# A change to a kernel

A Trainium2 kernel in raw Bass. Each change is traced through the code before it is run; then its result is given, and at the end why.

## The inputs

From the reference program:

~~~python
kernel_name = 'mk_flamingo_gated_d1_seqx_r4_f24a72'
~~~

The reference program's inputs, by name, type and shape:

~~~text
x: float32 [32, 128, 512]
ctx_1024: float32 [32, 128, 256]
fside_BxSx2_0: float32 [32, 128, 2]
g_xattn: float32 [1]
g_ffn: float32 [1]
L0_xattn_Wq: float32 [512, 512]
L0_xattn_Wkv: float32 [256, 1024]
L0_xattn_Wout: float32 [512, 512]
L0_xattn_bout: float32 [512]
L0_ffn_w1: float32 [2048, 512]
L0_ffn_b1: float32 [2048]
L0_ffn_ln_g: float32 [2048]
L0_ffn_ln_b: float32 [2048]
L0_ffn_w2: float32 [512, 2048]
L0_ffn_b2: float32 [512]
~~~

## The kernel

This version passes the check below. Parts that the changes do not touch are left out, as marked.

~~~python
from contextlib import ExitStack
import numpy as np
import concourse.bass as bass
from concourse import mybir
F32 = mybir.dt.float32
F32R = mybir.dt.float32r
BF16 = mybir.dt.bfloat16
F16 = mybir.dt.float16
U32 = mybir.dt.uint32
ALU = mybir.AluOpType
ACT = mybir.ActivationFunctionType
AX_X = mybir.AxisListType.X
AX_XY = mybir.AxisListType.XY
P = 128
# ... lines 15 to 19 left out
F16_BASE = 1536.0
# ... lines 21 to 26 left out
def at_least(eng, sem, value):
    if not (isinstance(value, int) and value <= 0):
        eng.wait_ge(sem, value)
def wait_apart(eng, sem, value, passed):
    eng.wait_ge(sem, value)
    if not isinstance(value, int):
        eng.sem_inc(passed, 1)
class Steps:
    def __init__(self, eng, sem, base):
        self.eng, self.sem, self.count = eng, sem, base
    def then(self, ins, apart=None):
        self.count = self.count + 1
        ins.then_inc(self.sem, 1)
# ... lines 40 to 43 left out
def build(nc, x, ctx_in, pos, g_xattn, g_ffn, Wq, Wkv, Wout, bout, w1, b1, ln_g, ln_b, w2, b2, out):
    NT, S, D = x.shape
    DC = ctx_in.shape[2]
    F = w1.shape[0]
    HD = D // HEADS
    assert S == P and HD == 16 and D == 512
    KD, KC, KF = D // P, DC // P, F // P
    NF = F // 512
    AXES = pos.shape[2]
    HALF = HD // AXES // 2
# ... lines 54 to 57 left out
    with ExitStack() as keep:
        def sb(name, shape, dt=F32):
            return keep.enter_context(nc.sbuf_tensor(name, shape, dt))
        def sem(name):
            return keep.enter_context(nc.semaphore(name))
        identf = sb("identf", [P, P])
        identb = sb("identb", [P, P], BF16)
        identh = sb("identh", [P, P], F16)
# ... lines 66 to 69 left out
        w1T = sb("w1T", [P, KD, F], BF16)
        w2T = sb("w2T", [P, KF, D], BF16)
        Wqh, Wql = sb("Wqh", [P, KD, D], F32R), sb("Wql", [P, KD, D], F32R)
        Wkvh, Wkvl = sb("Wkvh", [P, KC, 2 * D], F32R), sb("Wkvl", [P, KC, 2 * D], F32R)
        Woh, Wol = sb("Woh", [P, KD, D], F32R), sb("Wol", [P, KD, D], F32R)
# ... lines 75 to 87 left out
        with ExitStack() as tmp:
# ... lines 89 to 92 left out
            stage = tb("stage", [P, KF * D])
            tern = tb("tern", [P, KF * D], BF16)
            neg = tb("neg", [P, KF * D], BF16)
# ... lines 96 to 108 left out
            ps_t = [tmp.enter_context(nc.psum_tensor(f"ps_t{n}", [P, 8, P], BF16)) for n in range(4)]
# ... lines 110 to 131 left out
            NB = 4
            groups = [(0, g) for g in range(KF * KD // 8)] + [(1, g) for g in range(KF * KD // 8)]
            with nc.Block() as block:
                @block.sync
                def _(sp):
                    sp.dma_start(stage[:, :].rearrange("p (j d) -> p j d", d=D), w1_v).then_inc(s_stage, 16)
                    for dst, src in ((g_row, ln_g), (b_row, ln_b), (bout_row, bout), (b2_row, b2)):
                        sp.dma_start(dst[:, :], src.partition_broadcast(P)).then_inc(s_small, 16)
                    sp.wait_ge(s_b1z, 1)
                    for n in range(NF):
# ... lines 142 to 150 left out
                    sp.dma_start(stage[:, 0:KD * D].rearrange("p (c n) -> p c n", n=D),
# ... lines 152 to 154 left out
                    sp.dma_start(stage[:, 4096:4096 + KD * D].rearrange("p (c n) -> p c n", n=D),
                                 Wout.rearrange("(c p) n -> p c n", p=P)).then_inc(s_stage, 16)
                @block.gpsimd
                def _(pool):
# ... lines 159 to 166 left out
                def _(dve):
# ... lines 168 to 180 left out
                    dve.wait_ge(s_b1, 16 * NF)
# ... lines 182 to 185 left out
                    step.then(dve.tensor_tensor(b1f[:, :], b1f[:, :], b1h[:, :], ALU.subtract))
# ... lines 187 to 191 left out
                    for j in range(HALF):
                        freq = float(np.float32(ROPE_BASE) ** np.float32(-j / HALF))
                        ins = dve.tensor_scalar(ang[:, :, j::HALF], posT[:, :, :], freq, None, ALU.mult)
                        if j < HALF - 1:
                            ins.then_inc(s_steps, 1)
                            step.count += 1
                    step.then(ins)
                    for shift, dst in ((0.0, red), (float(np.pi / 2), redc)):
# ... lines 200 to 206 left out
                        step.then(dve.tensor_scalar(turn[:, :, :], turn[:, :, :], ROUND, None, ALU.subtract))
                        step.then(dve.scalar_tensor_tensor(dst[:, :, :], turn[:, :, :], -TWO_PI_HI, ang[:, :, :],
                                                           ALU.mult, ALU.add))
                        step.then(dve.scalar_tensor_tensor(dst[:, :, :], turn[:, :, :], -TWO_PI_LO, dst[:, :, :],
                                                           ALU.mult, ALU.add))
                        if shift != 0.0:
                            step.then(dve.tensor_scalar(dst[:, :, :], dst[:, :, :], shift, None, ALU.add))
                        lim = 3.1415925
                        step.then(dve.tensor_scalar(dst[:, :, :], dst[:, :, :], lim, -lim, ALU.min, ALU.max))
                    dve.sem_inc(s_red, 1)
                    def ternary(n):
# ... lines 218 to 224 left out
                        if n:
                            dve.wait_ge(s_wt, KF * KD // 8)
# ... lines 227 to 230 left out
                        step.then(dve.tensor_tensor(tern[:, :], tern[:, :], neg[:, :], ALU.subtract))
# ... lines 232 to 235 left out
                    dve.tensor_reduce(wmax[:, 0:1], stage[:, 0:KD * D], AX_X, ALU.max,
# ... lines 237 to 240 left out
                    for n, (_, hi, lo) in enumerate(mats):
                        dve.wait_ge(s_hi, n + 1)
                        dve.tensor_tensor(lo[:, :, :].rearrange("p c n -> p (c n)"),
                                          stage[:, 2048 * n:2048 * (n + 1)],
                                          hi[:, :, :].rearrange("p c n -> p (c n)").bitcast(F32),
                                          ALU.subtract).then_inc(s_split, 1)
# ... lines 247 to 260 left out
                def _(act):
# ... lines 262 to 268 left out
                    act.activation(b1s[:, :], b1f[:, :], ACT.Copy)
                    for n, (m, g) in enumerate(groups):
                        act.wait_ge(s_wt, n + 1)
                        dst = (w1T[:, g % KD, 1024 * (g // KD):1024 * (g // KD) + 1024] if m == 0
                               else w2T[:, 2 * g:2 * g + 2, :].rearrange("p a n -> p (a n)"))
                        act.activation(dst, ps_t[n % NB][:, :, :].rearrange("p a n -> p (a n)"),
                                       ACT.Copy).then_inc(s_wtc, 1)
                    act.wait_ge(s_stage, 16 * 5)
                    for n, (_, hi, lo) in enumerate(mats):
                        act.activation(hi[:, :, :].rearrange("p c n -> p (c n)"),
                                       stage[:, 2048 * n:2048 * (n + 1)], ACT.Copy).then_inc(s_hi, 1)
                @block.tensor
                def _(pe):
# ... lines 282 to 286 left out
                    for n, (m, g) in enumerate(groups):
# ... lines 288 to 292 left out
                        for b in range(8):
                            if m == 0:
                                blk = tern[:, :].rearrange("p (j d) -> p j d", d=D)[
                                    :, 8 * (g // KD) + b, P * (g % KD):P * (g % KD) + P]
# ... lines 297 to 299 left out
                            ins = pe.transpose(ps_t[n % NB][:, b, :], blk, identb[:, :])
                        ins.then_inc(s_wt, 1)
# ... lines 302 to 310 left out
        xTh, xTl = sb("xTh", [P, KD, P], F32R), sb("xTl", [P, KD, P], F32R)
# ... lines 312 to 315 left out
        halves = [sb(f"halves{n}", [P, HEADS, 4, HD], F16) for n in range(2)]
        LO = (1, 2)
        QT = sb("QT", [P, PAIRS, P], F16)
        KT = sb("KT", [P, PAIRS, P], F16)
# ... lines 320 to 323 left out
        mT = sb("mT", [P, P], BF16)
# ... lines 325 to 328 left out
        aTh, aTl = sb("aTh", [P, KD, P], F32R), sb("aTl", [P, KD, P], F32R)
# ... lines 330 to 335 left out
        r3T = sb("r3T", [P, P], F32R)
        xqT = sb("xqT", [P, KD, P], BF16)
        xb2 = [sb(f"xb2_{n}", [P, D]) for n in range(2)]
        hid = [sb(f"hid{n}", [P, F]) for n in range(2)]
        sc_c = {n: sb(f"scc_{n}", [P, 1]) for n in ("sum", "neg_mu", "var", "rstd", "ms", "rms", "clip", "scale",
                                                "mul", "dq")}
        sums = sb("sums", [P, 4])
        amax3, ssq3 = sb("amax3", [P, 2]), sb("ssq3", [P, 2])
        zqT = sb("zqT", [P, KF, P], BF16)
        y_out = [sb(f"y_out{n}", [P, D]) for n in range(2)]
        bank = [keep.enter_context(nc.psum_tensor(f"bank{n}", [P, 512], F32)) for n in range(8)]
        bS, bO, bR = bank[0:2], bank[2:4], bank[4:8]
# ... lines 348 to 371 left out
        s_vs = sem("s_vs")
# ... lines 373 to 375 left out
        s_mTp = sem("s_mTp")
        s_mT = sem("s_mT")
# ... lines 378 to 385 left out
        s_o = sem("s_o")
        s_x1 = sem("s_x1")
        s_ln2 = sem("s_ln2")
        s_rs2 = sem("s_rs2")
        s_x1n = sem("s_x1n")
# ... lines 391 to 397 stand in the diff
        s_var3 = sem("s_var3")
        s_zg = sem("s_zg")
        s_zs = sem("s_zs")
        s_z = sem("s_z")
        s_amax = sem("s_amax")
        s_ssq = sem("s_ssq")
        s_rs1 = sem("s_rs1")
        s_rstd3, s_rms3 = sem("s_rstd3"), sem("s_rms3")
# ... lines 406 to 412 stand in the diff
        s_hi3 = sem("s_hi3")
        s_dve_passed, s_pool_passed = sem("s_dve_passed"), sem("s_pool_passed")
        STK = 4
        LN_STEPS, TAB_STEPS, NORM_STEPS, RS1_STEPS, RS2_STEPS, Q1_STEPS = 2, 7, 2, 3, 7, 4
        INV_STEPS, RMS3_STEPS, QZ_STEPS = 3, 3, 4
        HF = F // 2
# ... lines 419 to 432 left out
        def loads_done(t, par):
            return 16 * (t // 2 + 1) if isinstance(t, int) else t * 8 + (16 - 8 * par)
        def integers(t, width):
            return t[:, :].bitcast(F16)[:, 0:2 * width:2]
        with nc.Block() as block:
            @block.sync
            def _(sp):
                def body(b, par, on):
                    l, _, _, _, _, e = stages(b)
                    rp = (par + 1) % 2
                    if on[0]:
                        at_least(sp, s_xn, l - 1)
                        at_least(sp, s_xb, l - 1)
                        sp.dma_start(x_in[par][:, :], x[l, :, :]).then_inc(s_x[par], 16)
                        at_least(sp, s_cTp, l - 1)
                        at_least(sp, s_cmax, l - 1)
                        sp.dma_start(c_in[par][:, :], ctx_in[l, :, :]).then_inc(s_c[par], 16)
                    if on[5]:
                        sp.wait_ge(s_out, e + 1)
                        sp.dma_start(out[e, :, :], y_out[rp][:, :]).then_inc(s_store[rp], 16)
# ... lines 453 to 456 left out
            def _(pe):
                def split_terms(dst, hT, lT, Wh, Wl, chunks, cols, signal):
                    terms = [(s, w, c) for s, w in ((hT, Wh), (hT, Wl), (lT, Wh)) for c in range(chunks)]
                    for n, (s, w, c) in enumerate(terms):
                        ins = pe.matmul(dst, s[:, c, :], w[:, c, cols], start=(n == 0),
                                        stop=(n == len(terms) - 1))
                        if n == len(terms) - 1:
                            ins.then_inc(signal, 1)
                        yield
                def some(steps, n):
                    for _ in range(n):
                        if next(steps, 0) == 0:
                            return
                def body(b, par, on):
                    l, r, _, c, d, e = stages(b)
                    rp = (par + 1) % 2
                    ON_L, ON_R, ON_B, ON_C, ON_D, ON_E = on
                    def shifted_chunk(k):
                        if k == 0:
                            pe.wait_ge(s_mT, b + 1)
# ... lines 477 to 479 left out
                        for p in range(4):
                            pair = 4 * (k // 2) + p
                            dst = bS[k % 2][:, P * p:P * p + P]
                            pe.matmul(dst, KT[row:row + 64, pair, :], QT[row:row + 64, pair, :],
                                      start=True, stop=False)
                            ins = pe.matmul(dst, sel[row:row + 64, 4 * k + p:4 * k + p + 1].broadcast_to([64, P]),
                                            mT[row:row + 64, :], start=False, stop=True)
                        ins.then_inc(s_ST, 1)
                    def value_chunk(k):
                        pe.wait_ge(s_exp, b * NCH + k + 1)
                        if k == 0:
                            pe.wait_ge(s_vs, b + 1)
                            at_least(pe, s_x1, b)
                        for p in range(4):
                            head = 8 * (k // 2) + 2 * p + k % 2
                            ins = pe.matmul(bO[k // 4][32 * p:32 * p + 32, P * (k % 4):P * (k % 4) + P],
                                            v_sb[par][:, head, :], probs[k % 2][:, p, :], start=True, stop=True)
                        ins.then_inc(s_PV, 1)
                    def projections():
                        pe.wait_ge(s_xTh, r + 1)
                        pe.wait_ge(s_xTl, r + 1)
                        yield from split_terms(bR[1][:, :], xTh, xTl, Wqh, Wql, KD, slice(0, D), s_q)
# ... lines 502 to 512 stand in the diff
                            pe.transpose(bR[0][:, :].bitcast(F16)[:, P * j:P * j + P],
                                         rows[:, P * j:P * j + P], identh[:, :])
                        pe.wait_ge(s_inv, INV_STEPS * (c + 1))
                        pe.transpose(bR[0][:, 256:256 + P], r3[:, :], identf[:, :]).then_inc(s_xqTp, 1)
# ... lines 517 to 528 stand in the diff
                                ins = pe.matmul(dst[:, :], xqT[:, kc, :], w1T[:, kc, 512 * n:512 * n + 512],
                                                start=False, stop=(kc == KD - 1))
                                if kc == KD - 1:
                                    ins.then_inc(s_h, 1)
                                yield
                    def stack_chunk(n):
# ... lines 535 to 538 left out
                        for m in range(8):
                            pair = 8 * (n % 2) + m
                            src = halves[n // 2][:, 2 * pair:2 * pair + 2, :, :].rearrange("p h s d -> p (h s d)")
                            ins = pe.transpose(bS[n % 2][:, :].bitcast(F16)[:, P * m:P * m + P], src,
                                               identh[:, :])
                        ins.then_inc(s_stk, 1)
                    def score_chunk(k):
# ... lines 546 to 551 left out
                        for p in range(4):
                            pair = 4 * (k // 2) + p
                            ins = pe.matmul(bS[k % 2][:, P * p:P * p + P], QT[row:row + 64, pair, :],
                                            KT[row:row + 64, pair, :], start=True, stop=True)
                        ins.then_inc(s_S, 1)
                    def hidden_rows():
                        pe.wait_ge(s_zq, d + 1)
                        rows = integers(hid[par], F)
                        for half in range(2):
                            if ON_R:
                                pe.wait_ge(s_rope, 2 * r + half + 1)
                            for j in range(8):
                                m = 8 * half + j
# ... lines 565 to 580 stand in the diff
                            yield
                    def out_projection():
                        pe.wait_ge(s_norm, NORM_STEPS * (b + 1))
                        for j in range(KD):
                            ins = pe.transpose(bO[1][:, P * j:P * j + P], attn[:, P * j:P * j + P],
                                               identf[:, :])
                        ins.then_inc(s_aTp, 1)
                        yield
                        pe.wait_ge(s_aTh, b + 1)
# ... lines 590 to 607 stand in the diff
                            for j in range(4):
                                ins = pe.transpose(bO[half][:, P * j:P * j + P],
                                                   oT[:, half, P * j:P * j + P], identf[:, :])
                            ins.then_inc(s_oq, 1)
# ... lines 612 to 638 stand in the diff
                        pe.wait_ge(s_c[par], loads_done(l, par))
# ... lines 640 to 646 stand in the diff
                        ins.then_inc(s_cTp, 1)
                    some(ffn, 99)
                    if ON_R:
                        pe.wait_ge(s_nm, 2 * r + 2)
                        if ON_B:
                            pe.wait_ge(s_aTh, b + 1)
                            pe.wait_ge(s_aTl, b + 1)
                        pe.transpose(bO[1][:, :].bitcast(BF16)[:, 0:P],
                                     nm[:, :, :, :].rearrange("p a b h -> p (a b h)"),
                                     identb[:, :]).then_inc(s_mTp, 1)
                run(pe, body)
            @block.scalar
            def _(act):
# ... lines 660 to 666 stand in the diff
                        act.wait_ge(s_ST, b * NCH + k + 1)
                        at_least(act, s_PV, b * NCH + k - 1)
                        act.activation(probs[k % 2][:, :, :].rearrange("p a n -> p (a n)"), bS[k % 2][:, :],
                                       ACT.Exp, scale=e_scale[par][:, 0:1]).then_inc(s_exp, 1)
                    def values_out(half):
                        act.wait_ge(s_PV, b * NCH + 4 * half + 4)
                        act.activation(oT[:, half, :], bO[half][:, :], ACT.Copy).then_inc(s_oT, 1)
                    def high_half(n):
                        at_least(act, s_zero, 2)
                        act.wait_ge(s_roped, 2 * r + n + 1)
                        act.activation(halves[n][:, :, 0:3:2, :] if n == 0 else halves[n][:, :, 0:2, :],
                                       roped[n][:, :].rearrange("p (h d) -> p h d", d=HD).unsqueeze(2)
                                       .broadcast_to([P, HEADS, 2, HD]), ACT.Copy).then_inc(s_qhi, 1)
                    def stack_out(n):
                        act.wait_ge(s_stk, STK * r + n + 1)
                        act.activation((QT if n < 2 else KT)[:, 0:8, :].rearrange("p c n -> p (c n)"),
# ... lines 683 to 754 stand in the diff
                                       accum_out=sc_c["var"][:, :]).then_inc(s_var3, 1)
                    if ON_R:
                        fetch_table(ACT.Exp)
                    if ON_L:
                        act.wait_ge(s_xTp, l + 1)
                        act.activation(xTh[:, :, :].rearrange("p c n -> p (c n)"), bR[1][:, :],
                                       ACT.Copy).then_inc(s_xTh, 1)
# ... lines 762 to 770 stand in the diff
                for n in range(2):
                    pool.memset(halves[n][:, :, 3, :], 0.0).then_inc(s_zero, 1)
                    pool.memset(v_sb[n][:, :, HD:2 * HD], 1.0).then_inc(s_one, 1)
                def inverse_root(step, dst, src, scale):
                    step.then(pool.tensor_scalar(dst, src, scale, EPS, ALU.mult, ALU.add))
                    step.then(pool.tensor_tensor(dst, dst, neg_half[:, :], ALU.pow))
                def body(b, par, on):
                    l, r, _, c, d, e = stages(b)
                    rp = (par + 1) % 2
                    ON_L, ON_R, ON_B, ON_C, ON_D, ON_E = on
                    def plus_bias(half):
                        cols = slice(HF * half, HF * half + HF)
                        pool.wait_ge(s_zs, d + 1)
                        pool.tensor_tensor(hid[par][:, cols], hid[par][:, cols], b_row[:, cols],
                                           ALU.add).then_inc(s_z, 1)
                    if ON_C:
                        at_least(pool, s_xq, c)
# ... lines 788 to 792 left out
                        at_least(pool, s_aTp, c + 1)
# ... lines 794 to 800 left out
                    if ON_D:
                        pool.wait_ge(s_rstd3, 2 * d + 2)
                        wait_apart(pool, s_zg, d + 1, s_pool_passed)
                        pool.tensor_scalar(hid[par][:, :], hid[par][:, :], sc_c["rstd"][:, 0:1], 1.0, ALU.mult,
                                           ALU.mult).then_inc(s_zs, 1)
                    if ON_R:
# ... lines 807 to 810 left out
                    if ON_C:
# ... lines 812 to 814 left out
                    if ON_D:
                        plus_bias(0)
                    if ON_R:
                        for n in range(2):
                            pool.wait_ge(s_qhi, 2 * r + n + 1)
                            pool.wait_ge(s_roped, 2 * r + n + 1)
                            pool.tensor_tensor(halves[n][:, :, LO[n], :],
                                               roped[n][:, :].rearrange("p (h d) -> p h d", d=HD),
                                               halves[n][:, :, 0, :], ALU.subtract).then_inc(s_qlo, 1)
                    if ON_D:
                        plus_bias(1)
                    if ON_L:
                        at_least(pool, s_xTp, l)
# ... lines 828 to 832 left out
                        wait_apart(pool, s_x[par], loads_done(l, par), s_pool_passed)
                        pool.tensor_scalar(xn[:, :], x_in[par][:, :], neg_mu1[:, 0:1], rs1[:, 0:1], ALU.add,
                                           ALU.mult).then_inc(s_xn, 1)
                    if ON_D:
                        step = Steps(pool, s_rms3, RMS3_STEPS * d)
                        at_least(pool, s_qz, QZ_STEPS * d)
                        pool.wait_ge(s_ssq, 2 * d + 2)
                        step.then(pool.tensor_tensor(sc_c["ms"][:, :], ssq3[:, 0:1], ssq3[:, 1:2], ALU.add),
                                  apart=s_pool_passed)
                        inverse_root(step, sc_c["rms"][:, :], sc_c["ms"][:, :], 1.0 / F)
                    if ON_L:
                        at_least(pool, s_tab, TAB_STEPS * l)
# ... lines 845 to 847 left out
                    if ON_R:
                        pool.wait_ge(s_x[rp], loads_done(r, rp))
                        at_least(pool, s_x1, r - 1)
                        pool.tensor_tensor(xb[rp][:, :], x_in[rp][:, :], bout_row[:, :], ALU.add).then_inc(s_xb, 1)
                    if ON_C:
                        if ON_E:
                            pool.wait_ge(s_out, e + 1)
                        pool.wait_ge(s_x1, c + 1)
                        pool.tensor_tensor(xb2[rp][:, :], x1[:, :], b2_row[:, :], ALU.add).then_inc(s_xb2, 1)
                        pool.wait_ge(s_gelu, c + 1)
                        pool.tensor_tensor(sc_c["neg_mu"][:, :], sc_c["sum"][:, :], neg_inv_f[:, :],
                                           ALU.mult).then_inc(s_mu3, 1)
                        wait_apart(pool, s_var3, c + 1, s_pool_passed)
                        inverse_root(Steps(pool, s_rstd3, 2 * c), sc_c["rstd"][:, :], sc_c["var"][:, :], 1.0 / F)
                run(pool, body)
            @block.vector
            def _(dve):
                def body(b, par, on):
                    l, r, _, c, d, e = stages(b)
                    rp = (par + 1) % 2
                    ON_L, ON_R, ON_B, ON_C, ON_D, ON_E = on
                    def low_part(dst, src_ps, hi, ready, count, signal):
                        dve.wait_ge(ready, count)
                        dve.tensor_tensor(dst[:, :, :].rearrange("p c n -> p (c n)"), src_ps,
                                          hi[:, :, :].rearrange("p c n -> p (c n)").bitcast(F32),
                                          ALU.subtract).then_inc(signal, 1)
                    def rotate(n):
                        src, cs, sn, ready = ((bR[1], cs_q, sn_q, s_q), (bR[2], cs_k, sn_k, s_k))[n]
                        def view(t):
                            return t[:, :].rearrange("p (h f e) -> p h f e", f=NANG, e=2)
                        if n == 0:
                            dve.wait_ge(s_tab, TAB_STEPS * (r + 1))
                            at_least(dve, s_qlo, 2 * r)
                        dve.wait_ge(ready, r + 1)
                        dve.tensor_tensor(view(rope_c[n]), view(src),
                                          cs[:, :].unsqueeze(1).unsqueeze(3).broadcast_to([P, HEADS, NANG, 2]),
                                          ALU.mult)
                        dve.tensor_tensor(view(rope_s[n]), view(src)[:, :, :, ::-1],
                                          sn[:, :, :].unsqueeze(1).broadcast_to([P, HEADS, NANG, 2]),
                                          ALU.mult).then_inc(s_rope, 1)
                    def largest(half):
                        dve.wait_ge(s_z, 2 * d + half + 1)
                        dve.tensor_reduce(amax3[:, half:half + 1], hid[par][:, HF * half:HF * half + HF], AX_X,
                                          ALU.max, apply_absolute_value=True).then_inc(s_amax, 1)
                    def stack_out(n):
# ... lines 893 to 898 stand in the diff
                                          bS[k % 2][:, :].rearrange("p (a n) -> p a n", n=P), AX_X, ALU.max,
                                          negate=True).then_inc(s_max, 1)
                    if ON_D:
# ... lines 902 to 917 stand in the diff
                        dve.wait_ge(s_x1n, c + 1)
                        q1.then(dve.tensor_reduce(sc_b["amax"][:, :], x1n[:, :], AX_X, ALU.max,
                                                  apply_absolute_value=True))
                        dve.wait_ge(s_rs2, RS2_STEPS * (c + 1))
# ... lines 922 to 926 left out
                        dve.tensor_scalar(dq1[rp][:, :], sc_b["clip"][:, :], inv_sw[:, 0:1], 1.0 / QMAX, ALU.mult,
                                          ALU.mult).then_inc(s_inv, 1)
                    if ON_L:
                        ln1 = Steps(dve, s_ln1, l * LN_STEPS)
                        dve.wait_ge(s_x[par], loads_done(l, par))
                        ln1.then(dve.bn_stats(st1[:, :], x_in[par][:, :]), apart=s_dve_passed)
                        dve.bn_aggr(mv1[:, :], st1[:, :]).then_inc(s_ln1, 1)
                    if ON_C:
                        dve.wait_ge(s_inv, INV_STEPS * c + 1)
                        inv.count = INV_STEPS * c + 1
                        inv.then(dve.reciprocal(sc_b["inv_dq"][:, :], dq1[rp][:, :]))
                        r3_v = r3[:, :].rearrange("p (n c) -> p n c", c=32)
                        inv_v = sc_b["inv_dq"][:, :].unsqueeze(1)
                        at_least(dve, s_xqTp, c)
                        dve.tensor_single_scalar(r3_v[:, :, 0:3:2].bitcast(U32),
                                                 inv_v.broadcast_to([P, NF, 2]).bitcast(U32),
                                                 0xFFFFF000, ALU.bitwise_and).then_inc(s_hi3, 1)
                    if ON_L:
                        dve.wait_ge(s_c[par], loads_done(l, par))
                        at_least(dve, s_call, l)
                        dve.tensor_reduce(cmax[:, :], c_in[par][:, :], AX_X, ALU.max,
                                          apply_absolute_value=True).then_inc(s_cmax, 1)
                    if ON_C:
                        dve.wait_ge(s_hi3, c + 1)
                        dve.tensor_tensor(r3_v[:, :, 1], sc_b["inv_dq"][:, :].broadcast_to([P, NF]),
# ... lines 952 to 957 stand in the diff
                        if ON_C:
                            dve.wait_ge(s_xqTp, c + 1)
                        for half in range(2):
                            dve.wait_ge(s_oq, 2 * b + half + 1)
                            ins = dve.reciprocal(rden[:, 16 * half:16 * half + 16],
                                                 bO[half][:, :].rearrange("p (g e) -> p g e", e=32)[:, :, HD])
                        ins.then_inc(s_norm, 1)
                        dve.wait_ge(s_norm, NORM_STEPS * b + 1)
                        for half in range(2):
                            for o in range(2):
                                src = bO[half][:, :].rearrange("p (j o q e) -> p j o q e", j=2, o=2, q=4)[
                                    :, :, o, :, 0:HD]
                                den = rden[:, 16 * half:16 * half + 16].rearrange(
                                    "p (j o q) -> p j o q", j=2, o=2)[:, :, o, :]
                                dst = attn[:, 256 * half:256 * half + 256].rearrange(
                                    "p (j q o d) -> p j q o d", j=2, q=4, o=2)[:, :, :, o, :]
                                ins = dve.tensor_tensor(dst, src, den.unsqueeze(3).broadcast_to([P, 2, 4, HD]),
                                                        ALU.mult)
                        ins.then_inc(s_norm, 1)
                    if ON_R:
                        stack_out(3)
                    if ON_D:
                        largest(1)
                    if ON_R:
                        maximum(0)
                        maximum(1)
                    if ON_D:
# ... lines 985 to 987 left out
                        step.then(dve.tensor_scalar(sc_c["clip"][:, :], amax3[:, 0:1], amax3[:, 1:2],
                                                    sc_c["rms"][:, 0:1], ALU.max, ALU.mult))
                        step.then(dve.tensor_scalar(sc_c["clip"][:, :], sc_c["clip"][:, :], CLIP, None, ALU.max))
                        step.then(dve.reciprocal(sc_c["scale"][:, :], sc_c["clip"][:, :]))
                        step.then(dve.tensor_scalar(sc_c["mul"][:, :], sc_c["scale"][:, :], QMAX,
                                                    sc_c["rms"][:, 0:1], ALU.mult, ALU.mult))
                        dve.tensor_scalar(sc_c["dq"][:, :], sc_c["clip"][:, :], dq2_row[:, 0:1], 1.0 / QMAX,
                                          ALU.mult, ALU.mult).then_inc(s_dq2, 1)
                        dve.wait_ge(s_ssq, 2 * d + 2)
                        dve.tensor_scalar(hid[par][:, :], hid[par][:, :], sc_c["mul"][:, 0:1], ROUND_F16,
                                          ALU.mult, ALU.add).then_inc(s_zq, 1)
                    if ON_R:
                        maximum(2)
                    if ON_B:
                        low_part(aTl, bO[1][:, :], aTh, s_aTh, b + 1, s_aTl)
# ... lines 1003 to 1007 left out
                                                       0x7F800000, ALU.bitwise_and)
                        yield dve.tensor_tensor(cpow[:, :], cpow[:, :], wk_pow[:, :], ALU.mult)
                        yield dve.reciprocal(crec[:, :], cpow[:, :])
                    steps = table_steps() if ON_L else iter(())
                    for k in range(3, NCH):
                        if ON_R:
                            maximum(k)
                        ins = next(steps, None)
                        if ins is not None:
                            tab.then(ins)
                    if ON_L:
                        dve.tensor_tensor(e_scale[par][:, :], cpow[:, :], q_unscale[:, :], ALU.mult).then_inc(s_tab, 1)
                        cos_t, sin_t = cosT[:, l, :], sinT[:, l, :, :]
                        dve.tensor_scalar(cs_q[:, :], cos_t, q_range[:, 0:1], None, ALU.mult)
                        dve.tensor_scalar(sn_q[:, :, :], sin_t, q_range[:, 0:1], None, ALU.mult).then_inc(s_tab, 1)
                    if ON_R:
                        step = Steps(dve, s_nm, 2 * r)
                        twice = neg_max[:, :].unsqueeze(1).broadcast_to([P, 2, HEADS])
# ... lines 1026 to 1035 stand in the diff
                        dve.wait_ge(s_o, b + 1)
                        at_least(dve, s_xb2, b)
                        at_least(dve, s_x1n, b)
                        dve.wait_ge(s_xb, b + 1)
                        dve.scalar_tensor_tensor(x1[:, :], bO[0][:, :], tgate[:, 0:1], xb[par][:, :], ALU.mult,
# ... lines 1041 to 1067 left out
~~~

## The check

Each version is built for the chip and then run in the instruction-level simulator with its race detector on. The run must end, and the outputs must be finite and agree with the reference within bounds. A version can fail by a data race, a semaphore race, a deadlock, NaN or inf, wrong values, a read of memory that it has not written, or a refusal by the build. The simulator fills memory that was never written with NaN and refuses most reads of bytes that still belong to an earlier tile.

## Change 1, to the kernel above

~~~diff
--- before.py
+++ after.py
@@ -391,7 +391,7 @@
         s_q1 = sem("s_q1")
         s_inv = sem("s_inv")
         s_xq = sem("s_xq")
-        s_xqTp, s_xqT = sem("s_xqTp"), sem("s_xqT")
+        s_xqTp, s_xqT, s_r3T = sem("s_xqTp"), sem("s_xqT"), sem("s_r3T")
         s_h = sem("s_h")
         s_silu, s_gelu = sem("s_silu"), sem("s_gelu")
         s_mu3 = sem("s_mu3")
@@ -406,7 +406,8 @@
         s_qz = sem("s_qz")
         s_dq2 = sem("s_dq2")
         s_zq = sem("s_zq")
-        s_zqTp, s_zqT = sem("s_zqTp"), sem("s_zqT")
+        s_zqTp = sem("s_zqTp")
+        s_zqT = [sem("s_zqT0"), sem("s_zqT1")]
         s_y = sem("s_y")
         s_xb2 = sem("s_xb2")
         s_out = sem("s_out")
@@ -502,11 +503,12 @@
                         pe.wait_ge(s_cTh, r + 1)
                         pe.wait_ge(s_cTl, r + 1)
                         yield from split_terms(bR[2][:, :], cTh, cTl, Wkvh, Wkvl, KC, slice(0, D), s_k)
-                        if ON_E:
-                            pe.wait_ge(s_out, e + 1)
+                        at_least(pe, s_silu, c * NF)
                         yield from split_terms(bR[3][:, :], cTh, cTl, Wkvh, Wkvl, KC, slice(D, 2 * D), s_v)
                     def quantised_row():
                         pe.wait_ge(s_xq, c + 1)
+                        if ON_E:
+                            pe.wait_ge(s_out, e + 1)
                         at_least(pe, s_silu, c * NF)
                         rows = integers(x1n, D)
                         for j in range(KD):
@@ -517,12 +519,13 @@
                     def hidden():
                         for n in range(NF):
                             if n == 0:
-                                if ON_R:
-                                    pe.wait_ge(s_vs, r + 1)
-                                pe.wait_ge(s_xqT, 2 * c + 2)
+                                pe.wait_ge(s_xqT, c + 1)
+                                pe.wait_ge(s_r3T, c + 1)
+                            if n == 1 and ON_R:
+                                pe.wait_ge(s_vs, r + 1)
                             if n >= 2:
                                 pe.wait_ge(s_silu, c * NF + n - 1)
-                            dst = bR[3] if n % 2 == 0 else bR[0]
+                            dst = bR[0] if n % 2 == 0 else bR[3]
                             pe.matmul(dst[:, :], r3T[32 * n:32 * n + 3, :], b1s[32 * n:32 * n + 3, :],
                                       start=True, stop=False)
                             for kc in range(KD):
@@ -565,16 +568,16 @@
                                 ins = pe.transpose(bR[1 + half][:, :].bitcast(F16)[:, P * j:P * j + P],
                                                    rows[:, P * m:P * m + P], identh[:, :])
                             ins.then_inc(s_zqTp, 1)
-                    def ffn_out():
-                        if ON_R:
-                            pe.wait_ge(s_vs, r + 1)
-                        if ON_C:
-                            pe.wait_ge(s_silu, NF * c + 3)
-                        at_least(pe, s_out, d)
-                        for m in range(KF):
-                            if m % 8 == 0:
-                                pe.wait_ge(s_zqT, 2 * d + m // 8 + 1)
-                            ins = pe.matmul(bR[3][:, :], zqT[:, m, :], w2T[:, m, :], start=(m == 0),
+                    def ffn_out(half):
+                        if half == 0:
+                            if ON_C:
+                                pe.wait_ge(s_silu, NF * c + 3)
+                            at_least(pe, s_out, d)
+                            pe.wait_ge(s_zqT[0], d + 1)
+                        else:
+                            pe.wait_ge(s_zqT[1], e + 1)
+                        for m in range(8 * half, 8 * half + 8):
+                            ins = pe.matmul(bR[0][:, :], zqT[:, m, :], w2T[:, m, :], start=(m == 0),
                                             stop=(m == KF - 1))
                             if m == KF - 1:
                                 ins.then_inc(s_y, 1)
@@ -590,18 +593,26 @@
                         pe.wait_ge(s_aTl, b + 1)
                         yield from split_terms(bO[0][:, :], aTh, aTl, Woh, Wol, KD, slice(0, D), s_o)
                     proj = projections() if ON_R else iter(())
+                    ffn = ffn_out(1) if ON_E else iter(())
+                    hid_steps = hidden() if ON_C else iter(())
                     for k in range(NCH + 1):
                         if ON_B and k < NCH:
                             shifted_chunk(k)
-                        some(proj, 5)
+                        some(proj, (6, 6, 3, 3, 0, 2, 4, 0, 0)[k])
+                        some(ffn, (0, 0, 1, 2, 5, 0, 0, 0, 0)[k])
+                        if ON_C and k == 6:
+                            quantised_row()
                         if ON_B and k:
                             value_chunk(k - 1)
-                        if ON_C and k == 6:
-                            quantised_row()
+                        if k == 7:
+                            some(hid_steps, 4)
                     some(proj, 99)
+                    some(ffn, 99)
+                    some(hid_steps, 2)
                     if ON_R:
                         stack_chunk(0)
                         stack_chunk(1)
+                    some(hid_steps, 2)
                     if ON_B:
                         for half in range(2):
                             pe.wait_ge(s_oT, 2 * b + half + 1)
@@ -612,27 +623,24 @@
                     if ON_R:
                         stack_chunk(2)
                         stack_chunk(3)
-                    hid_steps = hidden() if ON_C else iter(())
                     outp = out_projection() if ON_B else iter(())
-                    ffn = ffn_out() if ON_D else iter(())
+                    ffn = ffn_out(0) if ON_D else iter(())
                     for k in range(NCH):
                         if ON_R:
                             score_chunk(k)
-                        if k < 4:
-                            some(hid_steps, 4)
+                        some(hid_steps, 4)
                         if k >= 1:
-                            some(outp, (0, 1, 2, 2, 3, 3, 3, 0)[k])
-                        if k == 3 and ON_D:
+                            some(outp, (0, 1, 0, 3, 3, 3, 3, 0)[k])
+                        if k == 5 and ON_D:
                             hidden_rows()
-                        if k >= 4:
-                            some(ffn, (3, 4, 4, 3)[k - 4])
+                    some(hid_steps, 99)
                     some(outp, 99)
                     if ON_L:
                         pe.wait_ge(s_xn, l + 1)
                         if ON_R:
                             pe.wait_ge(s_rope, 2 * r + 1)
                         if ON_D:
-                            pe.wait_ge(s_zqT, 2 * d + 1)
+                            pe.wait_ge(s_zqT[0], d + 1)
                         for j in range(KD):
                             ins = pe.transpose(bR[1][:, P * j:P * j + P], xn[:, P * j:P * j + P], identf[:, :])
                         ins.then_inc(s_xTp, 1)
@@ -640,7 +648,7 @@
                         if ON_R:
                             pe.wait_ge(s_rope, 2 * r + 2)
                         if ON_D:
-                            pe.wait_ge(s_zqT, 2 * d + 2)
+                            pe.wait_ge(s_zqT[1], d + 1)
                         for j in range(KC):
                             ins = pe.transpose(bR[2][:, P * j:P * j + P], c_in[par][:, P * j:P * j + P],
                                                identf[:, :])
@@ -660,7 +668,7 @@
                 def body(b, par, on):
                     l, r, _, c, d, e = stages(b)
                     rp = (par + 1) % 2
-                    ON_L, ON_R, ON_B, ON_C, ON_D, _ = on
+                    ON_L, ON_R, ON_B, ON_C, ON_D, ON_E = on
                     def fetch_table(func):
                         act.activation(table_probe[:, :], neg_half[:, :], func)
                     def exponential(k):
@@ -683,72 +691,69 @@
                                        bS[0][:, :].bitcast(F16), ACT.Copy).then_inc(s_stc[0], 1)
                     def squares(half):
                         act.wait_ge(s_z, 2 * d + half + 1)
-                        at_least(act, s_zqTp, 2 * d)
-                        act.activation(hid[rp][:, HF * half:HF * half + HF], hid[par][:, HF * half:HF * half + HF],
+                        if ON_E:
+                            act.wait_ge(s_y, e + 1)
+                        act.activation(zqT[:, 8 * half:8 * half + 8, :].rearrange("p c n -> p (c n)"),
+                                       hid[par][:, HF * half:HF * half + HF],
                                        ACT.Square, accum_out=ssq3[:, half:half + 1]).then_inc(s_ssq, 1)
                     def silu(n):
                         act.wait_ge(s_h, c * NF + n + 1)
-                        if ON_D:
-                            act.wait_ge(s_ssq, 2 * d + 2)
-                        act.activation(hid[rp][:, 512 * n:512 * n + 512], (bR[3] if n % 2 == 0 else bR[0])[:, :],
+                        at_least(act, s_zqTp, 2 * (c - 1) if isinstance(c, int) else c * 2 - 2)
+                        act.activation(hid[rp][:, 512 * n:512 * n + 512], (bR[0] if n % 2 == 0 else bR[3])[:, :],
                                        ACT.Silu, scale=dq1[rp][:, 0:1]).then_inc(s_silu, 1)
-                    def rows_out(half):
-                        act.wait_ge(s_zqTp, 2 * d + half + 1)
-                        act.activation(zqT[:, 8 * half:8 * half + 8, :].rearrange("p c n -> p (c n)"),
-                                       bR[1 + half][:, :].bitcast(F16), ACT.Copy,
-                                       bias=-F16_BASE).then_inc(s_zqT, 1)
                     if ON_B:
                         for k in range(5):
                             exponential(k)
                     if ON_R:
                         high_half(0)
+                    if ON_B:
+                        exponential(5)
+                    if ON_R:
+                        high_half(1)
+                    if ON_B:
+                        values_out(0)
+                        exponential(6)
+                    if ON_R:
                         act.wait_ge(s_v, r + 1)
                         at_least(act, s_one, 2)
                         act.activation(v_sb[rp][:, :, 0:HD], bR[3][:, :].rearrange("p (h d) -> p h d", d=HD),
                                        ACT.Copy).then_inc(s_vs, 1)
-                        high_half(1)
-                    if ON_B:
-                        exponential(5)
-                        values_out(0)
-                        exponential(6)
-                    if ON_D:
-                        squares(0)
                     if ON_B:
                         exponential(7)
                     if ON_C:
                         act.wait_ge(s_xqTp, c + 1)
-                        act.activation(xqT[:, :, :].rearrange("p c n -> p (c n)"),
-                                       bR[0][:, :].bitcast(F16)[:, 0:KD * P], ACT.Copy,
-                                       bias=-F16_BASE).then_inc(s_xqT, 1)
-                        act.activation(r3T[:, :], bR[0][:, 256:256 + P], ACT.Copy).then_inc(s_xqT, 1)
+                        act.activation(r3T[:, :], bR[0][:, 256:256 + P], ACT.Copy).then_inc(s_r3T, 1)
+                        fetch_table(ACT.Silu)
                     if ON_B:
                         values_out(1)
                     if ON_R:
                         stack_out(0)
+                    if ON_C:
+                        silu(0)
+                    if ON_D:
+                        squares(0)
+                    if ON_R:
+                        stack_out(2)
+                    if ON_C:
+                        silu(1)
                     if ON_D:
                         squares(1)
-                    if ON_R:
-                        stack_out(2)
-                    if ON_C:
-                        fetch_table(ACT.Silu)
+                    if ON_C:
+                        silu(2)
                     if ON_B:
                         act.wait_ge(s_aTp, b + 1)
                         act.activation(aTh[:, :, :].rearrange("p c n -> p (c n)"), bO[1][:, :],
                                        ACT.Copy).then_inc(s_aTh, 1)
                     if ON_C:
-                        silu(0)
-                        silu(1)
-                        silu(2)
-                    if ON_D:
-                        rows_out(0)
-                    if ON_C:
                         silu(3)
-                    if ON_D:
-                        rows_out(1)
-                    if ON_C:
                         act.wait_ge(s_silu, NF * (c + 1))
                         act.activation(hid[rp][:, :], hid[rp][:, :], ACT.Gelu,
                                        accum_out=sc_c["sum"][:, :]).then_inc(s_gelu, 1)
+                    if ON_D:
+                        act.wait_ge(s_zqTp, 2 * d + 1)
+                        act.activation(zqT[:, 0:8, :].rearrange("p c n -> p (c n)"),
+                                       bR[1][:, :].bitcast(F16), ACT.Copy, bias=-F16_BASE).then_inc(s_zqT[0], 1)
+                    if ON_C:
                         act.wait_ge(s_mu3, c + 1)
                         at_least(act, s_zqTp, 2 * c)
                         act.activation(hid[par][:, :], hid[rp][:, :], ACT.Square, bias=sc_c["neg_mu"][:, 0:1],
@@ -762,9 +767,6 @@
                         act.wait_ge(s_cTp, l + 1)
                         act.activation(cTh[:, :, :].rearrange("p c n -> p (c n)"), bR[2][:, 0:KC * P],
                                        ACT.Copy).then_inc(s_cTh, 1)
-                    if ON_R:
-                        act.wait_ge(s_mTp, r + 1)
-                        act.activation(mT[:, :], bO[1][:, :].bitcast(BF16)[:, 0:P], ACT.Copy).then_inc(s_mT, 1)
                 run(act, body)
             @block.gpsimd
             def _(pool):
@@ -893,6 +895,11 @@
                         dve.wait_ge(s_stk, STK * r + n + 1)
                         dve.tensor_copy((QT if n < 2 else KT)[:, 8:16, :].rearrange("p c n -> p (c n)"),
                                         bS[1][:, :].bitcast(F16)).then_inc(s_stc[1], 1)
+                    def rows_out():
+                        dve.wait_ge(s_ssq, 2 * d + 2)
+                        dve.wait_ge(s_zqTp, 2 * d + 2)
+                        dve.tensor_scalar(zqT[:, 8:16, :].rearrange("p c n -> p (c n)"), bR[2][:, :].bitcast(F16),
+                                          F16_BASE, None, ALU.subtract).then_inc(s_zqT[1], 1)
                     def maximum(k):
                         dve.wait_ge(s_S, r * NCH + k + 1)
                         dve.tensor_reduce(neg_max[:, 4 * k:4 * k + 4],
@@ -902,16 +909,16 @@
                         dve.wait_ge(s_var3, d + 1)
                         dve.scalar_tensor_tensor(hid[par][:, :], hid[par][:, :], sc_c["neg_mu"][:, 0:1],
                                                  g_row[:, :], ALU.add, ALU.mult).then_inc(s_zg, 1)
+                    if ON_R:
+                        rotate(0)
+                        rotate(1)
                     if ON_E:
                         dve.wait_ge(s_dq2, e + 1)
                         dve.wait_ge(s_y, e + 1)
                         dve.wait_ge(s_xb2, e + 1)
                         at_least(dve, s_store[rp], 16 * (e // 2) if isinstance(e, int) else e * 8 - 8 * rp)
-                        dve.scalar_tensor_tensor(y_out[rp][:, :], bR[3][:, :], sc_c["dq"][:, 0:1],
+                        dve.scalar_tensor_tensor(y_out[rp][:, :], bR[0][:, :], sc_c["dq"][:, 0:1],
                                                  xb2[rp][:, :], ALU.mult, ALU.add).then_inc(s_out, 1)
-                    if ON_R:
-                        rotate(0)
-                        rotate(1)
                     if ON_C:
                         q1 = Steps(dve, s_q1, Q1_STEPS * c)
                         inv = Steps(dve, s_inv, INV_STEPS * c)
@@ -952,6 +959,11 @@
                                           r3_v[:, :, 0], ALU.subtract).then_inc(s_inv, 1)
                     if ON_D:
                         largest(0)
+                    if ON_C:
+                        dve.wait_ge(s_xqTp, c + 1)
+                        dve.tensor_scalar(xqT[:, :, :].rearrange("p c n -> p (c n)"),
+                                          bR[0][:, :].bitcast(F16)[:, 0:KD * P], F16_BASE, None,
+                                          ALU.subtract).then_inc(s_xqT, 1)
                     if ON_R:
                         stack_out(1)
                     if ON_B:
@@ -1026,10 +1038,16 @@
                         dve.wait_ge(s_max, NCH * (r + 1))
                         step.then(dve.tensor_copy(nm[:, :, 0, :], twice))
                         dve.tensor_tensor(nm[:, :, 1, :], twice, nm[:, :, 0, :], ALU.subtract).then_inc(s_nm, 1)
+                    if ON_D:
+                        rows_out()
                     if ON_L:
                         dve.tensor_scalar(cs_k[:, :], cos_t, crec[:, 0:1], RANGE, ALU.mult, ALU.mult)
                         dve.tensor_scalar(sn_k[:, :, :], sin_t, crec[:, 0:1], RANGE, ALU.mult,
                                           ALU.mult).then_inc(s_tab, 1)
+                    if ON_R:
+                        dve.wait_ge(s_mTp, r + 1)
+                        dve.tensor_copy(mT[:, :], bO[1][:, :].bitcast(BF16)[:, 0:P]).then_inc(s_mT, 1)
+                    if ON_L:
                         low_part(xTl, bR[1][:, :], xTh, s_xTh, l + 1, s_xTl)
                         low_part(cTl, bR[2][:, 0:KC * P], cTh, s_cTh, l + 1, s_cTl)
                     if ON_B:
~~~

### Trace

1. Hunks in order.
- Semaphores: `s_r3T` is new, and `s_zqT` becomes a pair.
- Projections: the v part (bank bR[3]) waits `s_silu`. `quantised_row` (bR[0]) takes over the `s_out` wait.
- `hidden`: even n use bR[0], odd n bR[3].
- `ffn_out(half)`: accumulates in bR[0], half 0 in one body and half 1 in the next.
- PE schedule: new step counts for proj, ffn, hid_steps and outp. `hidden_rows` moves to k=5.
- xT/cT waits: they use the split pair.
- ACT: squares write scratch into zqT; only r3T and zqT[0:8] are copied here; the order is new; mT is removed.
- DVE: gains `rows_out` (zqT[8:16] from bR[2]), the xqT copy from bR[0], and mT. y reads bR[0] after the rotates.

2. Stage offsets. `x_in[par]` is used with l and `x_in[rp]` with r. `s_x1, r - 1` and the parities of hid and xb2 give l=b+2, r=b+1, c=b-1, d=b-2, e=b-3.

3. Do the projection counts finish v in time? `mats` takes 2048 columns each and Wkv holds KC*1024, so KC=2. The steps are 12 q + 6 k + 6 v = 24. The tuple 6,6,3,3,0,2,4 finishes q at k=1, k at k=3 and v at k=6. ACT waits `s_v` before `exponential(7)`, which `value_chunk(7)` needs at k=8. v is issued at k=6, so no cycle forms.

4. Does v overwrite live data in bR[3]? Its last readers are the previous body's silu(1) and silu(3). `at_least(pe, s_silu, c * NF)` covers all four. y no longer lives in bR[3]. Hidden n=1 waits `s_vs` r+1, and n=3 waits `s_silu` 4c+2, which is silu(1). With ON_R off, the `s_silu` wait in `quantised_row` has already covered the old readers. Closed.

5. bR[0] over a body. `ffn_out(1)` takes 1+2+5=8 steps at k=2,3,4, and the last increments `s_y`. DVE reads the bank and increments `s_out`. At k=6 `quantised_row` waits `s_out` e+1. Hidden n=0 at k=7 waits `s_xqT` c+1 and `s_r3T` c+1. n=2 waits `s_silu` 4c+1. `ffn_out(0)` waits `s_silu` 4c+3, which is silu(2), and `s_out` d. Each reuse is ordered after its reader.

6. Is the sum kept across two bodies? m=0 starts the group at the end of body b, and m=8..15 have start=False. Between them PE writes bO[1], bS, bO[0] and bR[1..3], none of them bR[0]. The Trainium skill's PSUM page says a start clears bits only in its own bank and quadrants, so the first half survives.

7. zqT hazards. Squares(half) writes zqT after `s_y` e+1, behind all readers of item e, and behind its writers through PE's waits. DVE's `rows_out` waits `s_ssq` 2d+2 before overwriting the second scratch half. ACT's copy waits `s_zqTp` 2d+1, which follows `s_zq`, which follows DVE's `s_ssq` 2d+2 wait, so squares(0) is complete. `ffn_out` half 0 waits `s_zqT[0]` d+1; half 1 waits `s_zqT[1]` e+1, from the previous body. The scratch is BF16, but `accum_out` is the fp32 `ssq3`; the ScalarE table page says it adds the fp32 results.

8. silu no longer waits `s_ssq`. Squares no longer write hid[rp]; `hidden_rows` of item c-2 still matters. `s_zqTp` 2(c-1) counts items 0..c-2. For c=0 and 1 the value is -2 and 0, skipped by `at_least`. Squares read hid[par], and DVE's in-place zq write waits `s_ssq`. Closed.

9. Deadlock in the first half. PE k=0 needs mT from the previous body, where DVE makes it after `s_mTp`. ACT `high_half(0)` and `high_half(1)` need rotates fed at k=1 and k=3. Exp5 is needed first by value_chunk(5) at k=6, and shifted chunk 5 precedes that. DVE waits `s_y` after both rotates; PE reaches it at k=4 needing only exp up to 2. `quantised_row` needs `s_xq`, whose producer is in left-out lines, and the inv steps, which DVE issues before its xqT wait. `largest(0)`, before xqT, needs `plus_bias(0)`, which Pool issues before its `s_qhi` waits. At k=7 `hidden` n=0 needs r3T, behind exp7: shifted_chunk(7) is issued, and `s_PV` needs chunk 5, done at k=6. No cycle.

10. Deadlock in the middle. After the loop two steps of n=1 run, then stack chunks 0 and 1, then two more steps that raise `s_h` to 4c+2. ACT runs values_out(1), stack_out(0), silu(0), squares(0), stack_out(2), silu(1). Stack chunk 2 follows only the oT transposes, which need values_out(1). Squares(1) needs plus_bias(1), after the `s_qhi` waits already met. Silu(2) needs n=2, issued after score_chunk(0), which comes after both ACT stack copies. n=3 at k=1 needs silu(1). All advance.

11. Score loop. outp takes 1 step at k=1 and 3 at each of k=3..6, total 13 = 1 transpose + 12 products. At k=3 it waits aTh (after silu(2)) and aTl. DVE reaches aTl after maximum(2), whose score chunk was issued at k=2. The DVE D steps before that need rms3 from Pool, which needs squares(1), earlier than aTh on ACT. `hidden_rows` at k=5 needs `s_zq`, before maximum(2). ACT's zqT copy comes after gelu, and var3's `s_zqTp` 2c = 2d+2 is met at k=5.

12. End of body. xT into bR[1] waits `s_zqT[0]` d+1; cT into bR[2] waits `s_zqT[1]` d+1, made by `rows_out` before DVE blocks on `s_mTp`. PE then runs ffn half 0 and the mT transpose, after `s_nm`. DVE copies mT, then xTl. The next body's shifted_chunk(0) waits `s_mT`, which also protects bO[1]. In tail bodies without R or B the ffn tuple still spends its eight steps. No cycle.

13. Two engines in one bank. xqT on DVE reads bR[0] fp32 columns 0..255, while r3T on ACT reads columns 256..383. Both wait only for `s_xqTp` c+1, and neither waits for the other. Could this count as a bank conflict? The bytes are disjoint and both are reads, so no value depends on their order in a memory-race sense. The PSUM page nevertheless says ScalarE and VectorE reads of one bank × quadrant collide on silicon. Whether the simulator's detector flags read against read is not shown. This stays open as the main risk.

14. Values and legality. Transposed halves hold integers offset by 1536; DVE subtracts `F16_BASE` as ACT did with a bias, into BF16 in SBUF. VectorE may read PSUM at fp16. Each new DVE operation has one PSUM tensor input. mT is a BF16 copy. Legal.

15. Weighing: all reuse of bR[0], bR[3] and zqT closes, and the schedule has no printed cycle. The riskiest new ordinary access is the split accumulation in bR[0], closed by `pe.wait_ge(s_out, e + 1)` in `quantised_row`. What remains is the unordered read pair of step 13, a bank conflict only if reads count against reads. A pass is forecast, with B as the alternative.

Verdict before the run: it passes the check (chance of passing: 68 in 100).

### Result

The version failed with a data race.

~~~text
PsumBankConflict: PSUM bank conflict (core 0): Activation READ(bank4) and the earlier DVE READ(bank4) both use PSUM bank 4, partitions 0-31, and nothing orders them: the earlier instruction is DVE instruction #160 and engine Activation is only synchronized with DVE instructions through #159.
Prior Instruction I-4999 : DVE TensorScalarPtr wait:S[s_xqTp]>=1 out=[dt.bfloat16@xqT_set:[[512, 128], [1, 512]]] in=[dt.float16@bank4_set:[[1024, 128], [1, 512]], 1536] op0=AluOpType.subtract reverse0=False op1=AluOpType.bypass reverse1=False apply_transpose=False is_tensor_scalar_addr=False is_scalar_tensor_tensor=False is_tensor_tensor_scan=False negate_second_output=False  update:S[s_xqT]++1
Current Instruction I-3449 : ACT Activation wait:S[s_xqTp]>=1 out=[dt.float32r@r3T_set:[[128, 128], [1, 128]]] in=[dt.float32@bank4_set+256:[[512, 128], [1, 128]], 0, 1, 0] func=ActivationFunctionType.Copy  update:S[s_r3T]++1
~~~

## Trying a fix

Step 13 left this open: bank4 is bR[0], `bR` being `bank[4:8]`. The DVE read is the `xqT` copy raising `s_xqT`, the Activation read the `r3T` copy; both wait only for `s_xqTp` at 1. One can wait for the other's count, and ACT's successors already need `s_xqT` through PE.

~~~diff
--- before.py
+++ after.py
@@ -723,4 +723,5 @@
                     if ON_C:
                         act.wait_ge(s_xqTp, c + 1)
+                        act.wait_ge(s_xqT, c + 1)
                         act.activation(r3T[:, :], bR[0][:, 256:256 + P], ACT.Copy).then_inc(s_r3T, 1)
                         fetch_table(ACT.Silu)
~~~

The `s_xqT` wait puts the ACT read after the DVE read's completion. DVE's path to `xqT` needs no `r3T`, and ACT's next PE-fed work already stands behind hidden n=0, which waits for `s_xqT`, so no new cycle is visible. The next increment of `s_xqT` follows `s_xqTp`, hence the old silu counts and this wait. The remaining risk is a second fault, perhaps in left-out lines, that the first one hid; passing is the likelier outcome. Chance of passing: 80 in 100.

The patched version passed the check.

The run bears the cause out, and the check met no second fault; the patched version was not run on a chip. That DVE reaches `xqT` without `r3T` rested partly on left-out lines, and the run shows that no cycle arose. `act.wait_ge(s_xqT, c + 1)` cures the fault by ordering the ACT read after the DVE read. The two copies no longer overlap, and ACT's `r3T` copy now also stands behind what DVE does before `xqT`, such as `largest(0)`; all of change 1 stays. A wait for `s_r3T` ahead of DVE's `xqT` copy is another place to mend, not tested here.

## Why change 1 failed

PSUM must be guarded by bank and 32-partition quadrant, so two engines reading disjoint columns still conflict: the check enforces it, and the PSUM page of the Trainium skill states it. Before the change ACT issued both copies, so one engine owned them. On a chip, if the reads overlap, the page measured `PSUM_COLLISION` and mostly wrong data. This kernel was not run on a chip.

The trace in hindsight. Step 13 found the exact pair and kept it open as the main risk, but with the reassurance "no value depends on their order in a memory-race sense". The page cited in that step includes reads against reads and says that colliding reads mostly return wrong data, so that reassurance does not hold on a chip either. Bank, quadrants and the single shared wait were all in the printed lines. Step 15 kept this unordered pair as what remained and still forecast a pass; it should have forecast a failure on it.

Step 5 asked only whether each reuse of bR[0] came after its readers, not whether two readers on different engines were ordered with each other.

Step 6 counts bR[3] among the banks written between the two halves of the sum. The v part first writes bR[3] at k=5, after the last product of half 1 at k=4; that bR[0] is not written in between still holds.

Step 4 says `at_least(pe, s_silu, c * NF)` covers the previous body's silus. The count fits: the previous body's item is c-1, whose four silus bring `s_silu` to 4c.

Step 14 checked that each operand was legal alone, which says nothing about concurrency. The trace named no second fault, and the patched version showed none.

To carry over. When a change puts accesses to one PSUM bank on two engines, check that every pair in the same 32-partition quadrant is ordered by a wait or a chain of waits, even when both only read and their columns are disjoint. A wait both share on the TensorE producer does not order them with each other.
